# Raw Bass version of a gated cross-attention plus ternary-weight FFN block: five hand-synchronised engine streams in a three-stage software pipeline over eight 128-token tiles

A Trainium2 kernel in raw Bass, reviewed for correctness before it was run.

## The reference

~~~python
import numpy as np
import jax
import jax.numpy as jnp
def _softmax(x, axis=-1):
    return jax.nn.softmax(x, axis=axis)
def _gelu(x):
    return jax.nn.gelu(x, approximate=True)
def _silu(x):
    return jax.nn.silu(x)
def _sigmoid(x):
    return jax.nn.sigmoid(x)
def _layernorm(x, axis=-1, eps=1e-05):
    m = jnp.mean(x, axis=axis, keepdims=True)
    v = jnp.var(x, axis=axis, keepdims=True)
    return (x - m) / jnp.sqrt(v + eps)
def _scatter_add(tgt, idx, src, axis=0):
    return tgt.at[idx].add(src)
def _segment_sum(src, seg, n):
    return jax.ops.segment_sum(src, seg, n)
kernel_name = 'mk_flamingo_gated_d1_seqx_r8_9c1302'
def setup_inputs(seed: int=0):
    np.random.seed(seed)
    _w = jnp.asarray
    def _rec_inputs():
        import jax
        import jax.numpy as jnp
        _rk = jax.random.key(seed)
        x = -0.000125 + 0.9999 * jax.random.normal(jax.random.fold_in(_rk, 1), (16, 64, 256), jnp.float32)
        _lenS = 64 - jax.random.randint(jax.random.fold_in(_rk, 7), (16,), 0, max(1, 64 // 4) + 1, jnp.int32)
        _lenS2 = 64 - jax.random.randint(jax.random.fold_in(_rk, 8), (16,), 0, max(1, 64 // 4) + 1, jnp.int32)
        _ctx_2048P = jax.random.normal(jax.random.fold_in(_rk, 11), (16, 16, 256), jnp.float32)
        _ctx_2048c = jax.random.dirichlet(jax.random.fold_in(_rk, 511), 0.3 * jnp.ones((16,), jnp.float32), (16, 64))
        _ctx_2048t = jnp.einsum('bsk,bkd->bsd', _ctx_2048c, _ctx_2048P)
        _ctx_2048t = _ctx_2048t * jax.lax.rsqrt(jnp.mean(jnp.square(_ctx_2048t)) + 1e-12) * 0.953939
        ctx_2048 = -1.52775e-05 + 0.999936 * (_ctx_2048t + 0.3 * jax.random.normal(jax.random.fold_in(_rk, 611), (16, 64, 256), jnp.float32))
        _g = jax.random.normal(jax.random.fold_in(_rk, 9001), (2, 1), jnp.float32)
        _g = jnp.sign(_g) * jnp.maximum(jnp.abs(_g), 1.0) + (_g == 0) * 1.0
        g_xattn = _g[0]
        g_ffn = _g[1]
        return (x, ctx_2048, g_xattn, g_ffn)
    x, ctx_2048, g_xattn, g_ffn = _rec_inputs()
    def _L0_xattn_setup():
        import jax, jax.numpy as jnp
        import numpy as np
        B, S, D, H = (4, 512, 256, 16)
        HD = D // H
        key = jax.random.key(seed)
        ks = jax.random.split(key, 12)
        sc = 1.0 / np.sqrt(D)
        inp = {'q': jax.random.normal(ks[0], (B, S, D), jnp.float32), 'k': jax.random.normal(ks[1], (B, S, D), jnp.float32), 'v': jax.random.normal(ks[2], (B, S, D), jnp.float32), 'Wq': jax.random.normal(ks[3], (D, D), jnp.float32) * sc, 'bq': jnp.zeros((D,), jnp.float32), 'Wk': jax.random.normal(ks[4], (D, D), jnp.float32) * sc, 'bk': jnp.zeros((D,), jnp.float32), 'Wv': jax.random.normal(ks[5], (D, D), jnp.float32) * sc, 'bv': jnp.zeros((D,), jnp.float32), 'Wo': jax.random.normal(ks[6], (D, D), jnp.float32) * sc, 'bo': jnp.zeros((D,), jnp.float32)}
        return inp
    _L0_xattn_all = _L0_xattn_setup()
    _L0_xattn_in = {k: v for k, v in _L0_xattn_all.items() if k in ('Wq', 'bq', 'Wk', 'bk', 'Wv', 'bv', 'Wo', 'bo')}
    del _L0_xattn_all
    def _L0_ffn_setup():
        import jax, jax.numpy as jnp
        import numpy as np
        EPS = 1e-05
        def activation_quant(x):
            scale = 127.0 / jnp.clip(jnp.max(jnp.abs(x), axis=-1, keepdims=True), EPS, None)
            xq = jnp.clip(jnp.round(x * scale), -128.0, 127.0) / scale
            return x + jax.lax.stop_gradient(xq - x)
        def weight_quant(w):
            scale = 1.0 / jnp.clip(jnp.mean(jnp.abs(w)), EPS, None)
            wq = jnp.clip(jnp.round(w * scale), -1.0, 1.0) / scale
            return w + jax.lax.stop_gradient(wq - w)
        def bitlinear(x, w):
            return jnp.einsum('bsd,od->bso', activation_quant(x), weight_quant(w))
        key = jax.random.key(seed)
        k1, k2, k3 = jax.random.split(key, 3)
        dim, inner = (256, 1024)
        x = jax.random.normal(k1, (4, 256, dim), dtype=jnp.float32)
        w1 = jax.random.normal(k2, (inner, dim), dtype=jnp.float32) * dim ** (-0.5)
        w2 = jax.random.normal(k3, (dim, inner), dtype=jnp.float32) * inner ** (-0.5)
        return {'x': x, 'w1': w1, 'w2': w2}
    _L0_ffn_all = _L0_ffn_setup()
    _L0_ffn_in = {k: v for k, v in _L0_ffn_all.items() if k in ('w1', 'w2')}
    del _L0_ffn_all
    return {'x': x, 'ctx_2048': ctx_2048, 'g_xattn': g_xattn, 'g_ffn': g_ffn, 'L0_xattn_Wq': _L0_xattn_in['Wq'], 'L0_xattn_bq': _L0_xattn_in['bq'], 'L0_xattn_Wk': _L0_xattn_in['Wk'], 'L0_xattn_bk': _L0_xattn_in['bk'], 'L0_xattn_Wv': _L0_xattn_in['Wv'], 'L0_xattn_bv': _L0_xattn_in['bv'], 'L0_xattn_Wo': _L0_xattn_in['Wo'], 'L0_xattn_bo': _L0_xattn_in['bo'], 'L0_ffn_w1': _L0_ffn_in['w1'], 'L0_ffn_w2': _L0_ffn_in['w2']}
def reference(x, ctx_2048, g_xattn, g_ffn, L0_xattn_Wq, L0_xattn_bq, L0_xattn_Wk, L0_xattn_bk, L0_xattn_Wv, L0_xattn_bv, L0_xattn_Wo, L0_xattn_bo, L0_ffn_w1, L0_ffn_w2):
    import jax
    import jax.numpy as jnp
    def _L0_xattn_ref(q, k, v, Wq, bq, Wk, bk, Wv, bv, Wo, bo):
        import jax, jax.numpy as jnp
        import numpy as np
        B, S, D, H = (4, 512, 256, 16)
        HD = D // H
        bs, sl, nf = q.shape
        Q = (q @ Wq.T + bq).reshape(bs, sl, H, HD)
        K = (k @ Wk.T + bk).reshape(bs, sl, H, HD)
        V = (v @ Wv.T + bv).reshape(bs, sl, H, HD)
        score = jnp.einsum('bshd,bsgd->bshg', Q, K)
        weight = jax.nn.softmax(score, axis=-1)
        attn = jnp.einsum('bshg,bsgd->bshd', weight, V).reshape(bs, sl, nf)
        return attn @ Wo.T + bo
    def _L0_ffn_ref(x, w1, w2):
        import jax, jax.numpy as jnp
        import numpy as np
        EPS = 1e-05
        def activation_quant(x):
            scale = 127.0 / jnp.clip(jnp.max(jnp.abs(x), axis=-1, keepdims=True), EPS, None)
            xq = jnp.clip(jnp.round(x * scale), -128.0, 127.0) / scale
            return x + jax.lax.stop_gradient(xq - x)
        def weight_quant(w):
            scale = 1.0 / jnp.clip(jnp.mean(jnp.abs(w)), EPS, None)
            wq = jnp.clip(jnp.round(w * scale), -1.0, 1.0) / scale
            return w + jax.lax.stop_gradient(wq - w)
        def bitlinear(x, w):
            return jnp.einsum('bsd,od->bso', activation_quant(x), weight_quant(w))
        h = bitlinear(x, w1)
        h = jax.nn.relu(h)
        return bitlinear(h, w2)
    x = x + jnp.tanh(g_xattn[0]) * _L0_xattn_ref(_layernorm(x, axis=-1), ctx_2048, ctx_2048, L0_xattn_Wq, L0_xattn_bq, L0_xattn_Wk, L0_xattn_bk, L0_xattn_Wv, L0_xattn_bv, L0_xattn_Wo, L0_xattn_bo)
    x = x + jnp.tanh(g_ffn[0]) * _L0_ffn_ref(_layernorm(x, axis=-1), L0_ffn_w1, L0_ffn_w2)
    return x
_drawn_inputs = setup_inputs
def setup_inputs(seed=0):
    import zlib
    import numpy as np
    out = dict(_drawn_inputs(seed))
    spreads = {'L0_xattn_bq': (0.0, 0.1),
     'L0_xattn_bk': (0.0, 0.1),
     'L0_xattn_bv': (0.0, 0.1),
     'L0_xattn_bo': (0.0, 0.1)}
    factors = {}
    for name, (base, spread) in spreads.items():
        noise = np.random.default_rng([zlib.crc32(name.encode()), seed]).standard_normal(out[name].shape)
        drawn = base * np.exp(spread * noise) if base else spread * noise
        out[name] = jnp.asarray(drawn.astype(out[name].dtype))
    for name, factor in factors.items():
        out[name] = (out[name] * factor).astype(out[name].dtype)
    return out
~~~

## The kernel

A first version; none has passed the check yet.

The kernel computes LayerNorm, per-token attention across heads, a tanh-gated residual, and a quantised two-layer FFN for eight tiles of 128 tokens. In trip `i`, part `a` starts attention for tile `i`, part `b` finishes attention and the second LayerNorm for tile `i-1`, and part `c` runs the FFN for tile `i-2`. The 16x16 head scores are packed as 32x32 tiles covering two tokens, with two extra contraction columns that push cross-token scores to -2^100. Every dependency is a counted semaphore that is never cleared, and rounding is done by adding and subtracting 1.5*2^23.

~~~python
from contextlib import ExitStack
import numpy as np
import concourse.bass as bass
from concourse import mybir
P = 128
H = 16
HD = 16
NQ = 4
NC = 4
NB = NQ * NC
BW = 32
EPS = 1e-5
MASKED = -float(2 ** 100)
ROUND = 1.5 * 2 ** 23
ALU = mybir.AluOpType
ACT = mybir.ActivationFunctionType
AX = mybir.AxisListType
F32 = mybir.dt.float32
BF16 = mybir.dt.bfloat16
def constants():
    c = np.zeros((P, P + 4), np.float32)
    c[:, :P] = np.eye(P)
    odd = np.arange(P) % 2
    c[:, P] = 1 - odd
    c[:, P + 1] = odd
    c[:, P + 2] = MASKED * odd
    c[:, P + 3] = MASKED * (1 - odd)
    return c
def build(nc, x, ctxT, g, wqT, wkT, wvT, woT, bq, bk, bv, bo, w1T, w2T, consts, out):
    NT, _, D = x.shape
    KC = D // P
    F = w1T.shape[1]
    FC = F // P
    NW = float(D * F)
    with ExitStack() as ctx:
        def sb(name, shape, dt=F32):
            return ctx.enter_context(nc.sbuf_tensor(name, shape, dt))
        def sem(name):
            return ctx.enter_context(nc.semaphore(name))
        cst = sb("cst", [P, P + 4])
        ident = cst[:, 0:P]
        ident_bf = sb("ident_bf", [P, P], BF16)
        ones = sb("ones", [P, P])
        neg_half = sb("neg_half", [P, 1])
        round_c = sb("round_c", [P, 1])
        wq_sb = sb("wq_sb", [P, KC, D])
        wkv_sb = sb("wkv_sb", [P, KC, 2 * D])
        wo_sb = sb("wo_sb", [P, KC, D])
        b_sb = sb("b_sb", [P, 4, D])
        tbo = sb("tbo", [P, D])
        g_sb = sb("g_sb", [P, 2])
        tg = sb("tg", [P, 2])
        w1_f = sb("w1_f", [P, KC, F])
        w2_f = sb("w2_f", [P, FC, D])
        w1_r = sb("w1_r", [P, KC, F])
        w2_r = sb("w2_r", [P, FC, D])
        w1_q = sb("w1_q", [P, KC, F], BF16)
        w2_q = sb("w2_q", [P, FC, D], BF16)
        wabs = sb("wabs", [P, 2])
        wmean = sb("wmean", [P, 2])
        wscale = sb("wscale", [P, 2])
        x_ln = sb("x_ln", [P, D])
        st1 = sb("st1", [P, 6])
        mv1 = sb("mv1", [P, 2])
        ve1 = sb("ve1", [P, 1])
        rstd1 = sb("rstd1", [P, 1])
        xn = sb("xn", [P, D])
        xnT = sb("xnT", [P, KC, P])
        ctx_sb = sb("ctx_sb", [P, KC, P])
        q_pad = sb("q_pad", [P, H, BW])
        k_pad = sb("k_pad", [P, H, BW])
        v_pad = sb("v_pad", [P, H, BW])
        q_t = sb("q_t", [P, BW, H])
        k_t = sb("k_t", [P, BW, H])
        v_t = sb("v_t", [P, BW, H])
        v_bd = sb("v_bd", [P, NB, 4 * HD])
        mx = sb("mx", [P, NB])
        sc = sb("sc", [P, NB, BW])
        ex = sb("ex", [P, NB, BW])
        den = sb("den", [P, NB])
        rden = sb("rden", [P, NB])
        pn = sb("pn", [P, NB, BW])
        p_t = sb("p_t", [P, NB, BW])
        o_tm = sb("o_tm", [64, 2, D])
        aT = sb("aT", [P, KC, P])
        x_r = sb("x_r", [P, D])
        xb = sb("xb", [P, D])
        x2 = sb("x2", [P, D])
        st2 = sb("st2", [P, 6])
        mv2 = sb("mv2", [P, 2])
        ve2 = sb("ve2", [P, 1])
        rstd2 = sb("rstd2", [P, 1])
        n2 = sb("n2", [P, D])
        am2 = sb("am2", [P, 1])
        rq2 = sb("rq2", [P, 1])
        sq2 = sb("sq2", [P, 1])
        y2 = sb("y2", [P, D])
        xq = sb("xq", [P, D], BF16)
        hs = sb("hs", [P, 1])
        x2c = sb("x2c", [P, D])
        xqT = sb("xqT", [P, KC, P], BF16)
        hmax = sb("hmax", [P, 1])
        ham = sb("ham", [P, 1])
        hrec = sb("hrec", [P, 1])
        hf = sb("hf", [P, 1])
        og = sb("og", [P, 1])
        h_sc = sb("h_sc", [P, F])
        hq = sb("hq", [P, F], BF16)
        hqT = sb("hqT", [P, FC, P], BF16)
        o_sb = sb("o_sb", [P, D])
        ps_s = ctx.enter_context(nc.psum_tensor("ps_s", [P, NQ, 512], F32))
        ps = [ctx.enter_context(nc.psum_tensor(f"ps{n}", [P, 512], F32)) for n in range(4)]
        ps_xT = ps[0][:, 0:D]
        ps_pv = ps[0][0:64, :]
        ps_aT = ps[0][:, 0:D]
        ps_q = ps[1][:, 0:D]
        ps_kv = ps[2][:, :]
        ps_vT = ps[2][:, :].rearrange("p (c q e) -> p c q e", c=NC, q=NQ)
        ps_wo = ps[2][:, 0:D]
        ps_xqT = ps[3][:, 0:KC * P // 2].bitcast(BF16)
        ps_h = [ps[1], ps[3]]
        ps_hqT = ps[3][:, :].bitcast(BF16)
        ps_y = ps[1][:, 0:D]
        ps_w = ps[3][:, 0:2]
        scores = ps_s[:, :, 0:NC * BW].rearrange("p q (c w) -> p q c w", c=NC)
        ld_c, ld_wq, ld_wkv, ld_b, ld_g = sem("ld_c"), sem("ld_wq"), sem("ld_wkv"), sem("ld_b"), sem("ld_g")
        ld_wo, ld_w1, ld_w2 = sem("ld_wo"), sem("ld_w1"), sem("ld_w2")
        ld_x, ld_ctx, ld_xr, st_out = sem("ld_x"), sem("ld_ctx"), sem("ld_xr"), sem("st_out")
        pad_zero, pads, ident_ok, ones_ok, tanh_ok, tbo_ok = (
            sem("pad_zero"), sem("pads"), sem("ident_ok"), sem("ones_ok"), sem("tanh_ok"), sem("tbo_ok"))
        wabs_ok, wsum_mm, wscaled, wrounded, wstep, wq_ok = (
            sem("wabs_ok"), sem("wsum_mm"), sem("wscaled"), sem("wrounded"), sem("wstep"), sem("wq_ok"))
        ln1_st, ln1_var, ln1_ve, rstd1_ok, xn_ok = (
            sem("ln1_st"), sem("ln1_var"), sem("ln1_ve"), sem("rstd1_ok"), sem("xn_ok"))
        xT_mm, xnT_ok, q_mm, kv_mm, q_biased, kv_biased, q_t_ok, k_t_ok, v_t_ok = (
            sem("xT_mm"), sem("xnT_ok"), sem("q_mm"), sem("kv_mm"), sem("q_biased"), sem("kv_biased"),
            sem("q_t_ok"), sem("k_t_ok"), sem("v_t_ok"))
        vT_mm, v_bd_ok, s_mm, mx_ok, sc_ok, ex_ok, den_ok, rden_ok, pn_ok, p_t_ok = (
            sem("vT_mm"), sem("v_bd_ok"), sem("s_mm"), sem("mx_ok"), sem("sc_ok"), sem("ex_ok"), sem("den_ok"),
            sem("rden_ok"), sem("pn_ok"), sem("p_t_ok"))
        pv_mm, o_tm_ok, aT_mm, aT_ok, wo_mm, xb_ok, x2_ok = (
            sem("pv_mm"), sem("o_tm_ok"), sem("aT_mm"), sem("aT_ok"), sem("wo_mm"), sem("xb_ok"), sem("x2_ok"))
        ln2_st, ln2_var, ln2_ve, rstd2_ok, n2_ok, am2_ok, rq2_ok, sq2_ok, y2_ok, xq_ok, hs_ok = (
            sem("ln2_st"), sem("ln2_var"), sem("ln2_ve"), sem("rstd2_ok"), sem("n2_ok"), sem("am2_ok"),
            sem("rq2_ok"), sem("sq2_ok"), sem("y2_ok"), sem("xq_ok"), sem("hs_ok"))
        x2c_ok, xqT_mm, xqT_ok, h_mm, hmax_ok, ham_ok, hrec_ok, hf_ok, og_ok = (
            sem("x2c_ok"), sem("xqT_mm"), sem("xqT_ok"), sem("h_mm"), sem("hmax_ok"), sem("ham_ok"),
            sem("hrec_ok"), sem("hf_ok"), sem("og_ok"))
        h_sc_ok, hq_ok, hqT_mm, hqT_ok, y_mm, o_ok = (
            sem("h_sc_ok"), sem("hq_ok"), sem("hqT_mm"), sem("hqT_ok"), sem("y_mm"), sem("o_ok"))
        def after(eng, semaphore, count):
            if not isinstance(count, int) or count > 0:
                eng.wait_ge(semaphore, count)
        def constants_in(eng):
            eng.wait_ge(ld_c, 16)
        block = ctx.enter_context(nc.Block())
        @block.sync
        def _(sp):
            sp.dma_start(x_ln[:], x[0]).then_inc(ld_x, 16)
            sp.dma_start(cst[:], consts).then_inc(ld_c, 16)
            sp.dma_start(ctx_sb[:], ctxT[0]).then_inc(ld_ctx, 16)
            sp.dma_start(wkv_sb[:, :, 0:D], wkT.rearrange("(k p) n -> p k n", p=P)).then_inc(ld_wkv, 16)
            sp.dma_start(wkv_sb[:, :, D:2 * D], wvT.rearrange("(k p) n -> p k n", p=P)).then_inc(ld_wkv, 16)
            sp.dma_start(x_r[:], x[0]).then_inc(ld_xr, 16)
            sp.dma_start(w1_f[:], w1T.rearrange("(k p) n -> p k n", p=P)).then_inc(ld_w1, 16)
            sp.dma_start(w2_f[:], w2T.rearrange("(k p) n -> p k n", p=P)).then_inc(ld_w2, 16)
            def step(i, a, b, c):
                if a and (not isinstance(i, int) or i + 1 < NT):
                    after(sp, xn_ok, i + 1)
                    sp.dma_start(x_ln[:], x[i + 1]).then_inc(ld_x, 16)
                    after(sp, kv_mm, i + 1)
                    sp.dma_start(ctx_sb[:], ctxT[i + 1]).then_inc(ld_ctx, 16)
                if b:
                    if not isinstance(i, int) or i < NT:
                        after(sp, xb_ok, i)
                        sp.dma_start(x_r[:], x[i]).then_inc(ld_xr, 16)
                if c:
                    after(sp, o_ok, i - 1)
                    sp.dma_start(out[i - 2], o_sb[:]).then_inc(st_out, 16)
            step(0, True, False, False)
            step(1, True, True, False)
            with sp.Fori(2, NT - 1) as i:
                step(i, True, True, True)
            step(NT - 1, True, True, True)
            step(NT, False, True, True)
            step(NT + 1, False, False, True)
            sp.wait_ge(st_out, 16 * NT)
        @block.gpsimd
        def _(pool):
            nc.gpsimd.memset(ones[:], 1.0).then_inc(ones_ok, 1)
            nc.gpsimd.memset(neg_half[:], -0.5).then_inc(ones_ok, 1)
            nc.gpsimd.memset(round_c[:], ROUND).then_inc(ones_ok, 1)
            nc.gpsimd.memset(v_bd[:], 0.0).then_inc(pad_zero, 1)
            pool.wait_ge(ones_ok, 3)
            pool.wait_ge(ln1_ve, 1)
            nc.gpsimd.tensor_tensor(rstd1[:], ve1[:], neg_half[:], ALU.pow).then_inc(rstd1_ok, 1)
            pool.wait_ge(ld_b, 64)
            pool.wait_ge(tanh_ok, 1)
            nc.gpsimd.tensor_tensor(tbo[:], b_sb[:, 3, :], tg[:, 0:1].to_broadcast([P, D]), ALU.mult).then_inc(tbo_ok, 1)
            def step(i, a, b, c):
                if b:
                    after(pool, tbo_ok, 1)
                    after(pool, ld_xr, i * 16)
                    after(pool, x2_ok, i - 1)
                    nc.gpsimd.tensor_tensor(xb[:], x_r[:], tbo[:], ALU.add).then_inc(xb_ok, 1)
                if a:
                    after(pool, rden_ok, i + 1)
                    after(pool, p_t_ok, i)
                    nc.gpsimd.tensor_tensor(pn[:], ex[:], rden[:].unsqueeze(2).to_broadcast([P, NB, BW]),
                                            ALU.mult).then_inc(pn_ok, 1)
                if b:
                    after(pool, ln2_ve, i)
                    after(pool, n2_ok, i - 1)
                    nc.gpsimd.tensor_tensor(rstd2[:], ve2[:], neg_half[:], ALU.pow).then_inc(rstd2_ok, 1)
                if a and (not isinstance(i, int) or i + 1 < NT):
                    after(pool, ln1_ve, i + 2)
                    nc.gpsimd.tensor_tensor(rstd1[:], ve1[:], neg_half[:], ALU.pow).then_inc(rstd1_ok, 1)
            step(0, True, False, False)
            step(1, True, True, False)
            with pool.Fori(2, NT - 1) as i:
                step(i, True, True, True)
            step(NT - 1, True, True, True)
            step(NT, False, True, True)
        @block.scalar
        def _(act):
            act.dma_start(wq_sb[:], wqT.rearrange("(k p) n -> p k n", p=P)).then_inc(ld_wq, 16)
            for n, bias in enumerate((bq, bk, bv, bo)):
                act.dma_start(b_sb[:, n, :], bias.partition_broadcast(P)).then_inc(ld_b, 16)
            act.dma_start(g_sb[:], g.partition_broadcast(P)).then_inc(ld_g, 16)
            act.dma_start(wo_sb[:], woT.rearrange("(k p) n -> p k n", p=P)).then_inc(ld_wo, 16)
            act.wait_ge(ld_g, 16)
            nc.scalar.activation(tg[:], g_sb[:], ACT.Tanh).then_inc(tanh_ok, 1)
            def weights():
                act.wait_ge(ld_w1, 16)
                nc.scalar.activation(w1_r[:], w1_f[:], ACT.Abs, accum_out=wabs[:, 0:1]).then_inc(wabs_ok, 1)
                act.wait_ge(ld_w2, 16)
                nc.scalar.activation(w2_r[:], w2_f[:], ACT.Abs, accum_out=wabs[:, 1:2]).then_inc(wabs_ok, 1)
                act.wait_ge(wscaled, 2)
                act.wait_ge(wabs_ok, 2)
                act.wait_ge(ones_ok, 3)
                nc.scalar.activation(w1_r[:], w1_f[:], ACT.Identity, bias=round_c[:], scale=wscale[:, 0:1]).then_inc(wrounded, 1)
                nc.scalar.activation(w2_r[:], w2_f[:], ACT.Identity, bias=round_c[:], scale=wscale[:, 1:2]).then_inc(wrounded, 1)
            def step(i, a, b, c):
                if a:
                    after(act, xT_mm, i + 1)
                    after(act, q_mm, i)
                    nc.scalar.activation(xnT[:].rearrange("p k t -> p (k t)"), ps_xT, ACT.Copy).then_inc(xnT_ok, 1)
                if c:
                    after(act, xqT_mm, i - 1)
                    after(act, h_mm, i - 2)
                    nc.scalar.activation(xqT[:].rearrange("p k t -> p (k t)"), ps_xqT, ACT.Copy).then_inc(xqT_ok, 1)
                    after(act, x2_ok, i - 1)
                    after(act, o_ok, i - 2)
                    nc.scalar.activation(x2c[:], x2[:], ACT.Copy).then_inc(x2c_ok, 1)
                if a:
                    after(act, vT_mm, i + 1)
                    after(act, pv_mm, i)
                    after(act, pad_zero, 1)
                    for j in range(4):
                        last = nc.scalar.activation(
                            v_bd[32 * j:32 * j + 32, :, :].rearrange("p (q c) (jj e) -> p c q jj e", q=NQ, jj=4)[:, :, :, j, :],
                            ps_vT[32 * j:32 * j + 32, :, :, 0:HD], ACT.Copy)
                    last.then_inc(v_bd_ok, 1)
                if c:
                    after(act, hf_ok, i - 1)
                    after(act, hq_ok, i - 2)
                    for n in range(2):
                        last = nc.scalar.activation(h_sc[:, 512 * n:512 * n + 512], ps_h[n][:], ACT.Relu, scale=hf[:])
                    last.then_inc(h_sc_ok, 1)
                if b:
                    after(act, aT_mm, i)
                    after(act, wo_mm, i - 1)
                    nc.scalar.activation(aT[:].rearrange("p k t -> p (k t)"), ps_aT, ACT.Copy).then_inc(aT_ok, 1)
                if a:
                    after(act, sc_ok, i + 1)
                    after(act, pn_ok, i)
                    nc.scalar.activation(ex[:], sc[:], ACT.Exp).then_inc(ex_ok, 1)
                if c:
                    after(act, hqT_mm, i - 1)
                    after(act, y_mm, i - 2)
                    nc.scalar.activation(hqT[:].rearrange("p k t -> p (k t)"), ps_hqT, ACT.Copy).then_inc(hqT_ok, 1)
            step(0, True, False, False)
            weights()
            step(1, True, True, False)
            with act.Fori(2, NT) as i:
                step(i, True, True, True)
            step(NT, False, True, True)
            step(NT + 1, False, False, True)
        @block.tensor
        def _(pe):
            pe.wait_ge(ld_c, 16)
            pe.wait_ge(ld_wq, 16)
            pe.wait_ge(ld_wkv, 32)
            def step(i, a, b, c):
                if a:
                    after(pe, xn_ok, i + 1)
                    after(pe, aT_ok, i - 1)
                    for k in range(KC):
                        last = nc.tensor.transpose(ps_xT[:, k * P:(k + 1) * P], xn[:, k * P:(k + 1) * P], ident)
                    last.then_inc(xT_mm, 1)
                if c:
                    after(pe, xq_ok, i - 1)
                    after(pe, hqT_ok, i - 2)
                    for k in range(KC):
                        last = nc.tensor.transpose(ps_xqT[:, k * P:(k + 1) * P], xq[:, k * P:(k + 1) * P], ident_bf[:])
                    last.then_inc(xqT_mm, 1)
                if a:
                    after(pe, xnT_ok, i + 1)
                    after(pe, o_ok, i - 2)
                    for k in range(KC):
                        last = nc.tensor.matmul(ps_q, xnT[:, k, :], wq_sb[:, k, :], start=(k == 0), stop=(k == KC - 1))
                    last.then_inc(q_mm, 1)
                    after(pe, ld_ctx, 16 * i + 16)
                    after(pe, x2_ok, i - 1)
                    for k in range(KC):
                        last = nc.tensor.matmul(ps_kv, ctx_sb[:, k, :], wkv_sb[:, k, :], start=(k == 0), stop=(k == KC - 1))
                    last.then_inc(kv_mm, 1)
                if b:
                    after(pe, p_t_ok, i)
                    after(pe, v_bd_ok, i)
                    if a:
                        after(pe, xnT_ok, i + 1)
                    after(pe, aT_ok, i - 1)
                    for n in range(NB):
                        last = nc.tensor.matmul(ps_pv[:, n * BW:(n + 1) * BW], v_bd[:, n, :], p_t[:, n, :], start=True, stop=True)
                    last.then_inc(pv_mm, 1)
                if c:
                    after(pe, xqT_ok, i - 1)
                    if a:
                        after(pe, q_biased, i + 1)
                    after(pe, o_ok, i - 2)
                    after(pe, wq_ok, 2)
                    for n in range(2):
                        for k in range(KC):
                            last = nc.tensor.matmul(ps_h[n][:], xqT[:, k, :], w1_q[:, k, 512 * n:512 * n + 512],
                                                    start=(k == 0), stop=(k == KC - 1))
                    last.then_inc(h_mm, 1)
                if a:
                    after(pe, v_t_ok, i + 1)
                    after(pe, kv_biased, 2 * i + 2)
                    for n in range(NC):
                        cols = v_t[:, 8 * n:8 * n + 8, :].rearrange("p t g -> p (t g)")
                        last = nc.tensor.transpose(ps[2][:, n * P:(n + 1) * P], cols, ident)
                    last.then_inc(vT_mm, 1)
                    constants_in(pe)
                    after(pe, q_t_ok, i + 1)
                    after(pe, k_t_ok, i + 1)
                    after(pe, sc_ok, i)
                    qv = q_t[:].rearrange("p (c j t) h -> p c j (t h)", c=NC, j=4)
                    kv = k_t[:].rearrange("p (c j t) h -> p c j (t h)", c=NC, j=4)
                    for n in range(NC):
                        for j in range(4):
                            for q in range(NQ):
                                r = slice(32 * q, 32 * q + 32)
                                last = nc.tensor.matmul(ps_s[32 * j:32 * j + 32, q, n * BW:(n + 1) * BW],
                                                        qv[r, n, j], kv[r, n, j], start=True, stop=True)
                    last.then_inc(s_mm, 1)
                if b:
                    constants_in(pe)
                    after(pe, o_tm_ok, i)
                    dst = ps_aT.rearrange("p (k b J l t) -> p k l J b t", k=KC, b=NB, J=2, l=2)
                    for k in range(KC):
                        for jl in range(2):
                            last = nc.tensor.transpose(dst[:, k, jl], o_tm[:, jl, k * P:(k + 1) * P], ident[0:64, 0:64])
                    last.then_inc(aT_mm, 1)
                    after(pe, aT_ok, i)
                    after(pe, ld_wo, 16)
                    if a:
                        after(pe, v_bd_ok, i + 1)
                    for k in range(KC):
                        last = nc.tensor.matmul(ps_wo, aT[:, k, :], wo_sb[:, k, :], start=(k == 0), stop=(k == KC - 1))
                    last.then_inc(wo_mm, 1)
                if c:
                    after(pe, hq_ok, i - 1)
                    after(pe, h_sc_ok, i - 1)
                    for k in range(FC):
                        last = nc.tensor.transpose(ps_hqT[:, k * P:(k + 1) * P], hq[:, k * P:(k + 1) * P], ident_bf[:])
                    last.then_inc(hqT_mm, 1)
                    after(pe, hqT_ok, i - 1)
                    for k in range(FC):
                        last = nc.tensor.matmul(ps_y, hqT[:, k, :], w2_q[:, k, :], start=(k == 0), stop=(k == FC - 1))
                    last.then_inc(y_mm, 1)
            step(0, True, False, False)
            pe.wait_ge(wabs_ok, 2)
            pe.wait_ge(ones_ok, 3)
            nc.tensor.matmul(ps_w, ones[:], wabs[:], start=True, stop=True).then_inc(wsum_mm, 1)
            step(1, True, True, False)
            with pe.Fori(2, NT) as i:
                step(i, True, True, True)
            step(NT, False, True, True)
            step(NT + 1, False, False, True)
        @block.vector
        def _(dve):
            nc.vector.memset(q_pad[:], 0.0).then_inc(pad_zero, 1)
            nc.vector.memset(k_pad[:], 0.0).then_inc(pad_zero, 1)
            nc.vector.memset(v_pad[:], 0.0).then_inc(pad_zero, 1)
            def ln1_stats(t):
                after(dve, ld_x, 16 * t + 16)
                nc.vector.bn_stats(st1[:], x_ln[:]).then_inc(ln1_st, 1)
            def ln1_mean(t):
                nc.vector.bn_aggr(mv1[:], st1[:]).then_inc(ln1_var, 1)
                after(dve, ln1_var, t + 1)
                after(dve, rstd1_ok, t)
                nc.vector.tensor_scalar(ve1[:], mv1[:, 1:2], EPS, None, ALU.add).then_inc(ln1_ve, 1)
            def normalise1(t):
                after(dve, rstd1_ok, t + 1)
                after(dve, xT_mm, t)
                nc.vector.tensor_scalar(xn[:], x_ln[:], mv1[:, 0:1], rstd1[:], ALU.subtract, ALU.mult).then_inc(xn_ok, 1)
            ln1_stats(0)
            dve.wait_ge(ln1_st, 1)
            ln1_mean(0)
            normalise1(0)
            dve.wait_ge(ld_c, 16)
            dve.wait_ge(pad_zero, 3)
            nc.vector.tensor_copy(q_pad[:, :, HD:HD + 2],
                                  cst[:, P:P + 2].unsqueeze(1).to_broadcast([P, H, 2])).then_inc(pads, 1)
            nc.vector.tensor_copy(k_pad[:, :, HD:HD + 2],
                                  cst[:, P + 2:P + 4].unsqueeze(1).to_broadcast([P, H, 2])).then_inc(pads, 1)
            nc.vector.tensor_copy(ident_bf[:], ident).then_inc(ident_ok, 1)
            dve.wait_ge(ld_b, 64)
            dve.wait_ge(pads, 2)
            def heads(ap):
                return ap.rearrange("p (h d) -> p h d", h=H)
            def weight_scales():
                dve.wait_ge(wsum_mm, 1)
                nc.vector.tensor_scalar(wmean[:], ps_w, 1.0 / NW, EPS, ALU.mult, ALU.max).then_inc(wscaled, 1)
                dve.wait_ge(wscaled, 1)
                nc.vector.reciprocal(wscale[:], wmean[:]).then_inc(wscaled, 1)
            def ternary_weights():
                for n, (wr, wb) in enumerate(((w1_r, w1_q), (w2_r, w2_q))):
                    dve.wait_ge(wrounded, n + 1)
                    nc.vector.tensor_scalar(wr[:], wr[:], ROUND - 1.0, ROUND + 1.0, ALU.max, ALU.min).then_inc(wstep, 1)
                    dve.wait_ge(wstep, n + 1)
                    nc.vector.tensor_scalar(wb[:], wr[:], -ROUND, None, ALU.add).then_inc(wq_ok, 1)
            def step(i, a, b, c):
                more = not isinstance(i, int) or i + 1 < NT
                if a:
                    after(dve, q_mm, i + 1)
                    after(dve, q_t_ok, i)
                    nc.vector.tensor_tensor(q_pad[:, :, 0:HD], heads(ps_q), heads(b_sb[:, 0, :]), ALU.add).then_inc(q_biased, 1)
                    after(dve, kv_mm, i + 1)
                    after(dve, v_t_ok, i)
                    nc.vector.tensor_tensor(k_pad[:, :, 0:HD], heads(ps_kv[:, 0:D]), heads(b_sb[:, 1, :]), ALU.add).then_inc(kv_biased, 1)
                    nc.vector.tensor_tensor(v_pad[:, :, 0:HD], heads(ps_kv[:, D:2 * D]), heads(b_sb[:, 2, :]), ALU.add).then_inc(kv_biased, 1)
                    after(dve, q_biased, i + 1)
                    after(dve, s_mm, i)
                    nc.vector.transpose(q_t[:].rearrange("p t h -> p h t"), q_pad[:]).then_inc(q_t_ok, 1)
                    after(dve, kv_biased, 2 * i + 2)
                    nc.vector.transpose(k_t[:].rearrange("p t h -> p h t"), k_pad[:]).then_inc(k_t_ok, 1)
                    after(dve, vT_mm, i)
                    nc.vector.transpose(v_t[:].rearrange("p t h -> p h t"), v_pad[:]).then_inc(v_t_ok, 1)
                if b:
                    after(dve, pv_mm, i)
                    after(dve, aT_mm, i - 1)
                    nc.vector.transpose(o_tm[:].rearrange("p l (h e) -> p h l e", h=H), ps_pv.rearrange("p (b h) -> p h b", h=H)).then_inc(o_tm_ok, 1)
                if c:
                    after(dve, h_mm, i - 1)
                    nc.vector.tensor_reduce(hmax2[:, 0:1], ps_h[0][:], AX.X, ALU.max)
                    nc.vector.tensor_reduce(hmax2[:, 1:2], ps_h[1][:], AX.X, ALU.max).then_inc(hmax_ok, 1)
                    after(dve, hmax_ok, i - 1)
                    nc.vector.tensor_tensor(hmax[:], hmax2[:, 0:1], hmax2[:, 1:2], ALU.max).then_inc(hmax_ok2, 1)
                    after(dve, hmax_ok2, i - 1)
                    after(dve, hs_ok, i - 1)
                    nc.vector.tensor_scalar(ham[:], hmax[:], 0.0, hs[:], ALU.max, ALU.mult).then_inc(ham_ok, 1)
                    after(dve, ham_ok, i - 1)
                    nc.vector.tensor_scalar(ham2[:], ham[:], EPS, 1.0 / 127.0, ALU.max, ALU.mult).then_inc(ham_ok2, 1)
                    after(dve, ham_ok2, i - 1)
                    nc.vector.reciprocal(hrec[:], ham2[:]).then_inc(hrec_ok, 1)
                    after(dve, hrec_ok, i - 1)
                    after(dve, h_sc_ok, i - 2)
                    nc.vector.tensor_tensor(hf[:], hrec[:], hs[:], ALU.mult).then_inc(hf_ok, 1)
                    after(dve, o_ok, i - 2)
                    nc.vector.tensor_scalar(og[:], ham2[:], wmean[:, 1:2], tg[:, 1:2], ALU.mult, ALU.mult).then_inc(og_ok, 1)
                if a:
                    after(dve, s_mm, i + 1)
                    after(dve, sc_ok, i)
                    nc.vector.tensor_reduce(mx[:], scores, AX.X, ALU.max).then_inc(mx_ok, 1)
                if c:
                    after(dve, h_sc_ok, i - 1)
                    after(dve, hqT_mm, i - 2)
                    nc.vector.tensor_scalar(hq[:], h_sc[:], ROUND, ROUND, ALU.add, ALU.subtract).then_inc(hq_ok, 1)
                if a:
                    after(dve, mx_ok, i + 1)
                    after(dve, ex_ok, i)
                    nc.vector.tensor_tensor(sc[:].rearrange("p (q c) w -> p q c w", q=NQ), scores,
                                            mx[:].rearrange("p (q c) -> p q c", q=NQ).unsqueeze(3).to_broadcast([P, NQ, NC, BW]),
                                            ALU.subtract).then_inc(sc_ok, 1)
                    if more:
                        ln1_stats(i + 1)
                        after(dve, ln1_st, i + 2)
                if b:
                    after(dve, wo_mm, i)
                    after(dve, xb_ok, i)
                    after(dve, x2c_ok, i - 1)
                    nc.vector.scalar_tensor_tensor(out=x2[:], in0=ps_wo, scalar=tg[:, 0:1], in1=xb[:],
                                                   op0=ALU.mult, op1=ALU.add).then_inc(x2_ok, 1)
                if a and more:
                    ln1_mean(i + 1)
                if a:
                    after(dve, ex_ok, i + 1)
                    after(dve, rden_ok, i)
                    nc.vector.tensor_reduce(den[:], ex[:], AX.X, ALU.add).then_inc(den_ok, 1)
                if b:
                    after(dve, x2_ok, i)
                    nc.vector.bn_stats(st2[:], x2[:]).then_inc(ln2_st, 1)
                    after(dve, ln2_st, i)
                if a:
                    after(dve, den_ok, i + 1)
                    after(dve, pn_ok, i)
                    nc.vector.reciprocal(rden[:], den[:]).then_inc(rden_ok, 1)
                if b:
                    nc.vector.bn_aggr(mv2[:], st2[:]).then_inc(ln2_var, 1)
                    after(dve, ln2_var, i)
                    after(dve, rstd2_ok, i - 1)
                    nc.vector.tensor_scalar(ve2[:], mv2[:, 1:2], EPS, None, ALU.add).then_inc(ln2_ve, 1)
                if a:
                    if more:
                        normalise1(i + 1)
                    after(dve, pn_ok, i + 1)
                    after(dve, pv_mm, i)
                    nc.vector.transpose(p_t[:], pn[:]).then_inc(p_t_ok, 1)
                if b:
                    after(dve, rstd2_ok, i)
                    nc.vector.tensor_scalar(n2[:], x2[:], mv2[:, 0:1], rstd2[:], ALU.subtract, ALU.mult).then_inc(n2_ok, 1)
                    after(dve, n2_ok, i)
                    nc.vector.tensor_reduce(am2[:], n2[:], AX.X, ALU.max, apply_absolute_value=True).then_inc(am2_ok, 1)
                    after(dve, am2_ok, i)
                    nc.vector.tensor_scalar(rq2[:], am2[:], EPS, 1.0 / 127.0, ALU.max, ALU.mult).then_inc(rq2_ok, 1)
                    after(dve, rq2_ok, i)
                    nc.vector.reciprocal(sq2[:], rq2[:]).then_inc(sq2_ok, 1)
                    after(dve, sq2_ok, i)
                    nc.vector.tensor_scalar(y2[:], n2[:], sq2[:], ROUND, ALU.mult, ALU.add).then_inc(y2_ok, 1)
                    if isinstance(i, int) and i == 1:
                        ternary_weights()
                    after(dve, ham_ok, i - 1)
                    after(dve, hf_ok, i - 1)
                    nc.vector.tensor_tensor(hs[:], rq2[:], wmean[:, 0:1], ALU.mult).then_inc(hs_ok, 1)
                    after(dve, y2_ok, i)
                    after(dve, xqT_mm, i - 1)
                    nc.vector.tensor_scalar(xq[:], y2[:], -ROUND, None, ALU.add).then_inc(xq_ok, 1)
                if c:
                    after(dve, y_mm, i - 1)
                    after(dve, x2c_ok, i - 1)
                    after(dve, og_ok, i - 1)
                    after(dve, st_out, 16 * (i - 2))
                    nc.vector.scalar_tensor_tensor(out=o_sb[:], in0=ps_y, scalar=og[:], in1=x2c[:],
                                                   op0=ALU.mult, op1=ALU.add).then_inc(o_ok, 1)
            hmax2 = sb("hmax2", [P, 2])
            ham2 = sb("ham2", [P, 1])
            hmax_ok2, ham_ok2 = sem("hmax_ok2"), sem("ham_ok2")
            dve.wait_ge(tanh_ok, 1)
            step(0, True, False, False)
            weight_scales()
            step(1, True, True, False)
            with dve.Fori(2, NT - 1) as i:
                step(i, True, True, True)
            step(NT - 1, True, True, True)
            step(NT, False, True, True)
            step(NT + 1, False, False, True)
def kernel(x, ctx_2048, g_xattn, g_ffn, L0_xattn_Wq, L0_xattn_bq, L0_xattn_Wk, L0_xattn_bk, L0_xattn_Wv, L0_xattn_bv,
           L0_xattn_Wo, L0_xattn_bo, L0_ffn_w1, L0_ffn_w2):
    import concourse.bacc as bacc
    from concourse.bass_utils import run_bass_kernel_spmd
    a = np.ascontiguousarray
    B, S, D = x.shape
    NT = B * S // P
    KC = D // P
    arrays = {
        "x": a(np.asarray(x).reshape(NT, P, D)),
        "ctxT": a(np.asarray(ctx_2048).reshape(NT, P, KC, P).transpose(0, 3, 2, 1)),
        "g": a(np.concatenate([np.asarray(g_xattn), np.asarray(g_ffn)])),
        "wqT": a(np.asarray(L0_xattn_Wq).T), "wkT": a(np.asarray(L0_xattn_Wk).T), "wvT": a(np.asarray(L0_xattn_Wv).T),
        "woT": a(np.asarray(L0_xattn_Wo).T),
        "bq": a(L0_xattn_bq), "bk": a(L0_xattn_bk), "bv": a(L0_xattn_bv), "bo": a(L0_xattn_bo),
        "w1T": a(np.asarray(L0_ffn_w1).T), "w2T": a(np.asarray(L0_ffn_w2).T),
        "consts": constants(),
    }
    nc = bacc.Bacc("TRN2", target_bir_lowering=False, num_devices=1)
    args = [nc.dram_tensor(f"{n}_dram", v.shape, mybir.dt.from_np(v.dtype), kind="ExternalInput").ap() for n, v in arrays.items()]
    out = nc.dram_tensor("out_dram", (NT, P, D), F32, kind="ExternalOutput").ap()
    build(nc, *args, out)
    r = run_bass_kernel_spmd(nc, [{f"{n}_dram": v for n, v in arrays.items()}], core_ids=[0])
    return r.results[0]["out_dram"].reshape(B, S, D)
~~~

## The check

The check is the build for the chip, then a run in the instruction-level simulator with its race detector on. The run must end, and the outputs must be finite and agree with the reference within bounds. The ways it can end:

A. it passes
B. a data race: two accesses to the same memory (SBUF, PSUM or DRAM) that nothing orders, a PSUM bank conflict among them
C. a semaphore race: a wait that different increments can meet, or an increment or clear that is not ordered with a wait and can change what the wait sees
D. deadlock or hang: instructions wait on each other for ever, whether the build finds the cycle, the simulator stops, or the run times out
E. NaN or inf turns up in an output or on the way
F. wrong values: finite, but they differ from the reference by more than the check allows
G. a read of memory that was never written or still holds another tile's data, or an access out of bounds
H. the build refuses the kernel: no space, an operand or instruction that the hardware rules do not allow, or a check of the builder such as low-precision accumulation
I. the chip stops the program with an error

## The review, before the run

**PSUM.** `ps_s` takes four banks and `ps[0..3]` one each, eight in all.
- `ps[0]` holds xT, pv, then aT. xT waits `aT_ok, i - 1`, pv waits `xnT_ok, i + 1`, and aT waits `o_tm_ok, i`. Safe.
- `ps[1]` holds q, h[0], then y. q and h wait `o_ok, i - 2`, h also waits `q_biased, i + 1`, and y follows `h_sc_ok, i - 1`. Safe.
- `ps[2]` holds kv, vT, then wo, guarded by `kv_biased, 2 * i + 2`, `v_bd_ok, i + 1` and `x2_ok, i - 1`. Trip NT has no kv, but `o_tm_ok` comes from DVE after the previous x2. Safe.
- `ps[3]` holds ps_w, xqT, h[1], then hqT, guarded by `hqT_ok, i - 2`, `xqT_ok, i - 1` and `h_sc_ok, i - 1`. ACT reads h only after `hf_ok`, so it never shares a bank with the DVE maximum.
- Score matmuls from row tile `32 * q` write only bank q. That avoids the row-tile collision described in the Trainium skill's PSUM page.

**SBUF reuse.** These are closed:
- `x_ln` by `xn_ok`, `ctx_sb` by `kv_mm`, `x_r` by `xb_ok`, and `o_sb` by `st_out, 16 * (i - 2)`.
- `x2` by `x2c_ok, i - 1`, `v_bd` and `p_t` by `pv_mm, i`, and `hs` by `ham_ok` and `hf_ok`.
- DVE read-after-write pairs carry explicit waits, as the skill's VectorE page demands.
- `ident_ok` is never awaited. PE first uses `ident_bf` after `xq_ok`, a much later increment of the same in-order DVE stream.

**Counts, NT = 8.**
- PE and ACT loop over 2..7, then run trips 8 and 9. DVE loops over 2..6, then runs 7, 8 and 9.
- Pool ends at trip 8, which is its last `b`.
- SP stores in trips 2..9: eight stores against `16 * NT`.
- `ld_b` (64) and `ld_wkv` (32) wait for every transfer sharing the semaphore.

**Deadlock.** Each engine's order within a trip was followed. `normalise1(i+1)` needs Pool's rstd1, which follows pn and rstd2. Their inputs `rden` and `ve2` come earlier on DVE. SP's wait on `o_ok` blocks no load that the same trip needs. No cycle was found.

**Layout.**
- Token = 8n + 2j + t with n = 4q + c. The score, v_bd and pv indices agree on this.
- `o_tm` partitions are (J, n, t), matching `dst[:, k, jl]` with columns 8b + 4J + 2l + t.
- Padding columns are zeroed, and the mask uses token parity, which is t.

**Numerics.** Masked scores are finite and exponentiate to 0. ROUND ± 1 is exact in fp32. The bf16 integers reach at most 127, so they are exact. The scales combine to rq2·wmean1 and ham2·wmean2, as the reference needs.

**Least trusted: `pad_zero`.** Pool adds 1 for `v_bd`; DVE adds 3 for `q_pad`, `k_pad` and `v_pad`. ACT waits for 1 and DVE for 3, although the total is 4. Taken alone, ACT's wait can be met by a DVE memset, and DVE's by Pool plus two of its own.

Other edges close the memory hazard. Pool issues the v_bd memset before the first `rstd1_ok`, and DVE's `normalise1(0)` waits for that. DVE has also passed `ln1_st >= 1`, which follows its three memsets. ACT arrives only after `vT_mm >= 1`, downstream of both. So all four increments precede both waits, given in-order completion on each engine. A detector that judges the semaphore by itself could still object.

**Build doubts.**
- The `o_tm` transpose has output [64,16,2,16] against input [64,16,32].
- `mx` is [128,16] against a reduction to [128,4,4].
- The PE transpose writes a four-dimensional output.
- Pool uses `ALU.pow`.

Element counts match everywhere, and no access pattern needs more than three free dimensions.

Chances: A 0.40, B 0.07, C 0.25, D 0.02, E 0.01, F 0.05, G 0.02, H 0.17, I 0.01.

Forecast: A.

## The result

The version passed the check.

## Why

The run ended, the detector raised nothing, and the outputs agreed with the reference. No earlier version and no run with a part left out is shown. What follows is therefore read from the code, and every slip named is not run.

**`pad_zero`.** Pool adds one for `v_bd` and DVE adds three for its padded buffers. ACT waits for 1 and DVE for 3, so neither count alone names its producer. Other edges do.
- Pool issues the `v_bd` memset before its first `rstd1_ok` increment.
- DVE passes `after(dve, rstd1_ok, t + 1)` in `normalise1(0)` before `dve.wait_ge(pad_zero, 3)`.
- DVE has also passed `dve.wait_ge(ln1_st, 1)`, which follows its own memsets.
- ACT comes to its wait after `after(act, vT_mm, i + 1)`, downstream of all this.

Given in-order completion on each engine, all four increments therefore come first. If the `v_bd` memset stood after Pool's prologue, a DVE memset could release ACT, and the zeroing could race with the copies into `v_bd`.

**PSUM banks shared over time.** `ps[1]` holds q, then h, then y. In trip i, q waits for `o_ok` at i - 2, which is the number of outputs finished in trips 2 to i - 1. The h matmuls wait for `q_biased`, and y follows `h_sc_ok`. `ps[2]` is closed by `x2_ok`, `kv_biased` and `v_bd_ok` in the same way. Lowering the `o_ok` count before q by one would let PE overwrite y while DVE may still be reading it. Some other guards are also covered by a second edge: `xn_ok` at i + 1, for example, already follows the x2 that kv waits for.

**Score matmuls.** The four row tiles `r = slice(32 * q, 32 * q + 32)` write `ps_s[32 * j:32 * j + 32, q, ...]`, so each row tile has its own bank. Different j land in different quadrants. Every score and `ps_pv` matmul is a whole group with `start=True, stop=True`. Clearing accumulate bits elsewhere in the bank therefore loses no partial sum.

**`hs` across stages.** In trip i, part c reads the scale of tile i - 2 before part b writes that of tile i - 1. The waits `after(dve, ham_ok, i - 1)` and `after(dve, hf_ok, i - 1)` stand before the write. Moving the write and its waits above part c would make DVE wait, from trip 2 on, for increments it issues only later. Moving the `hs` instruction alone, without the chain that computes `rq2`, would read `rq2` in trip 1 before anything has written it.

**DMA counts.** Each streaming buffer has one load or store in flight. For example, `x_r` is reloaded only after `after(sp, xb_ok, i)`. `ld_b` and `ld_wkv` have several transfers in flight but are awaited only at their totals, 64 and 32. The stores of trips 2 to 9 make eight, matching `16 * NT`.

**Layout.** A token is 8n + 2j + t with n = 4q + c. The score views, `v_bd`, `p_t` and `ps_pv` keep that order. The destination pattern `"p (k b J l t) -> p k l J b t"` restores it with j = 2J + l. Exchanging J and l there would give finite wrong values.

**Numerics.** The mask columns add exactly 0 for the same token and -2^100 for its neighbour, so the neighbour's weight becomes 0. Quantised values are integers of magnitude at most 127, exact in bf16. The real scales are applied once, through `hf` and `og`.

The evidence does not settle how the detector judges a semaphore with two producers, nor how close the outputs came to the bounds. It shows that this kernel built and passed, with its operand shapes and `ALU.pow` on Pool accepted.

## On a chip

The pass does not time real engines, so the completion order that the `pad_zero` argument needs remains open on a chip. The Trainium skill's GPSIMD Engine Reference says consecutive Pool instructions are no barrier between its cores, but that an instruction completes only when all eight are done. That `rstd1_ok` therefore also covers the earlier memset is an inference from that page and the code, not something a run shows.

## The review in hindsight

The forecast was right. The step that decided it was following `pad_zero` past its bare counts: "Other edges close the memory hazard." It then named the edges, `rstd1_ok`, `ln1_st` and `vT_mm`, and concluded that all four increments precede both waits. The bank-by-bank account of `ps[0..3]`, including the trip without kv, closed the hazards of sharing those banks.

The weights show where the review stayed unsure. After showing the increments to be ordered before the waits, the review still put 0.25 on C, for a detector that might judge the semaphore by itself. The wording of C, "a wait that different increments can meet", left that open. The build doubts were listed with only a general remark on element counts and dimensions, so 0.17 on H stayed partly unexamined. The review also did not say why `start=True` on many matmuls in one bank is harmless; each is a complete group.

## What to carry to other kernels

When one semaphore has increments from two engines, do not stop at the count. List every increment and look for other edges that place all of them before each wait; here they existed and the check passed. In a staged pipeline, write the order of users for each shared PSUM bank and count each guard at the first, steady and last trips. For tiled matmuls, check that different row tiles never write the same bank and quadrant at once, and that no accumulation group is left open when another begins there.
